# A change to a kernel

A Trainium2 kernel in raw Bass. Each change is traced through the code before it is run; then its result is given, and at the end why.

## The inputs

From the reference program:

~~~python
kernel_name = 'mk_adj_preln_d1_adj_r2_a637f5'
_drawn_inputs = setup_inputs
def setup_inputs(seed: int=0):
    np.random.seed(seed)
    _w = jnp.asarray
    def _rec_inputs():
        import jax
        import jax.numpy as jnp
        _gk = jax.random.key(seed)
        x = -0.0005207 + 1.001 * jax.random.normal(jax.random.fold_in(_gk, 1), (4096, 256), jnp.float32)
        _a = jax.random.bernoulli(jax.random.fold_in(_gk, 2), 0.00390625, (4096, 4096))
        _af = _a.astype(jnp.float32)
        adj = _af
        return (x, adj)
    x, adj = _rec_inputs()
    def _L0_gnn_setup():
        import jax, jax.numpy as jnp
        import numpy as np
        N = 2048
        INPUT_DIM = 256
        KEY_DIM = 64
        OUT_DIM = 256
        N_HEADS = 8
        IDENTITY_BIAS = 0.01
        MASK_VAL = 1e+16
        def _xavier(key, shape, gain=np.sqrt(2.0)):
            std = gain * np.sqrt(2.0 / (shape[-2] + shape[-1]))
            return jax.random.normal(key, shape, dtype=jnp.float32) * np.float32(std)
        key = jax.random.key(seed)
        kx, ka, kk, kq, kv, ko = jax.random.split(key, 6)
        node_matrix = jax.random.normal(kx, (N, INPUT_DIM), dtype=jnp.float32)
        adjacency_matrix = jax.random.bernoulli(ka, 0.01, (N, N)).astype(jnp.float32)
        Wks = _xavier(kk, (N_HEADS, INPUT_DIM, KEY_DIM))
        Wqs = _xavier(kq, (N_HEADS, INPUT_DIM, KEY_DIM))
        Wvs = _xavier(kv, (N_HEADS, INPUT_DIM, KEY_DIM))
        Wo = _xavier(ko, (N_HEADS, KEY_DIM, OUT_DIM))
        return {'node_matrix': node_matrix, 'adjacency_matrix': adjacency_matrix, 'Wks': Wks, 'Wqs': Wqs, 'Wvs': Wvs, 'Wo': Wo}
    _L0_gnn_all = _L0_gnn_setup()
    _L0_gnn_in = {k: v for k, v in _L0_gnn_all.items() if k in ('Wks', 'Wqs', 'Wvs', 'Wo')}
    del _L0_gnn_all
    return {'x': x, 'adj': adj, 'L0_gnn_Wks': _L0_gnn_in['Wks'], 'L0_gnn_Wqs': _L0_gnn_in['Wqs'], 'L0_gnn_Wvs': _L0_gnn_in['Wvs'], 'L0_gnn_Wo': _L0_gnn_in['Wo']}
def setup_inputs(seed=0):
    import zlib
    import numpy as np
    out = dict(_drawn_inputs(seed))
    spreads = {}
    factors = {}
    for name, (base, spread) in spreads.items():
        noise = np.random.default_rng([zlib.crc32(name.encode()), seed]).standard_normal(out[name].shape)
        drawn = base * np.exp(spread * noise) if base else spread * noise
        out[name] = jnp.asarray(drawn.astype(out[name].dtype))
    for name, factor in factors.items():
        out[name] = (out[name] * factor).astype(out[name].dtype)
    return out
~~~

## The kernel

This version passes the check below. Parts that the changes do not touch are left out, as marked.

~~~python
from contextlib import ExitStack
import concourse.bass as bass
from concourse import mybir
from concourse.alu_op_type import AluOpType as ALU
ACT = mybir.ActivationFunctionType
AX_X = mybir.AxisListType.X
F32 = mybir.dt.float32
F32R = mybir.dt.float32r
BF16 = mybir.dt.bfloat16
N, D, HEADS, KD = 4096, 256, 8, 64
P = 128
DC = D // P
GROUP = 4
GROUPS = HEADS // GROUP
QT = 2
QW = QT * P
PAIRS = N // QW
STEPS = PAIRS * GROUP
MT = N // P
SLOT = 1024
SPT = N // SLOT
SLOTS = QT * SPT
LATE = 16
LC = N - LATE * P
TS = (MT - LATE) // 2
QUAD = P // 32
HALVES = 2
SP_MOVES = [[((j - d) % QUAD, j) for j in range(2 * half, 2 * half + 2) for d in (1, 3)] for half in range(HALVES)]
POOL_MOVES = [[((j - d) % QUAD, j) for j in range(2 * half, 2 * half + 2) for d in (0, 2)] for half in range(HALVES)]
MOVED = 16 * len(SP_MOVES[0])
OWN_EVERY = SLOT // QW
RING = 4
BANK = 512
CH = 512
CR = CH // P
NC = N // CH
XB = 4
EARLY = NC // 2
ADJ_BEHIND = (NC - 3, NC - 1)
EPS = 1e-5
SCALE = float(KD) ** -0.5
IDENTITY_BIAS = 0.01
MASK_VAL = 1e16
LOWEST = -3.0e38
PIECES = [(LC, N), (0, SLOT), (SLOT, LC)]
NE = len(PIECES)
START = 1
PT_START = 2
def count(i, h, per, extra):
    return i * (GROUP * per) + (h * per + extra)
def staged_in(j):
    return divmod(j - SPT, HALVES)
def ring_used(s):
    if s >= RING:
        return s - RING + 1 + RING
    return [b for b in range(TS) if b % RING == s][-1] + 1 - TS + RING
def wait_apart(engine, sem, value, passed):
    engine.wait_ge(sem, value)
    engine.sem_inc(passed, 1)
def group_programs(nc, sem, g, before, x, hT, adj, bias, Wk, Wq, Wv, Wo, base, result, t, ahead):
    (K2, V, S, B, PT, QH, QL, hq, wq, wq_first, wo, O, Oodd, RB, acc, res, ident, notI, diag, mx, negm, sums, den, rden,
     stats, mv, rstd, half, xb, hc, wk, wv, psS, psT, psO, psP, rden_scratch, ones_set, consts) = t
    norm = g == 0
    if not norm:
        late_used_before, late_moved_before, late_sent_before, slot_masked_before, projected_before, o_summed_before, head_added_before, bias_kept_before, pt_free_before, project_before, next_w_before, next_h_before = before
# ... lines 66 to 75 left out
     v_act, v_dve) = (sem(f"{s}{g}") for s in (
         "w_in", "wv_in", "wqf_in", "wq_in", "wo_in", "half_set", "stat1", "aggr", "var_ready", "rstd_ready", "normed", "x_transposed", "h_ready",
         "k_proj", "v_proj", "k_hi", "k_lo", "v_act", "v_dve"))
    hq_in, base_in, stored = sem(f"hq_in{g}"), sem(f"base_in{g}"), sem(f"stored{g}")
    dve_passed, pool_passed = sem(f"dve_passed{g}"), sem(f"pool_passed{g}")
# ... lines 81 to 87 left out
     late_transposed, late_used, odd_copied, o_summed, rden_stored, rden_in) = (
        sem(f"{s}{g}") for s in (
            "bias_conv", "bias_ready", "q_proj", "q_hi", "q_lo", "scores_ready", "slot_masked", "row_ready",
            "probs_ready", "transposed", "pt_act", "pt_free", "o_ready", "projected", "summed", "den_ready",
            "head_added", "late_transposed", "late_used", "odd_copied", "o_summed",
            "rden_stored", "rden_in"))
    def wait_taken(engine, i, h, s):
        engine.wait_ge(pt_act, count(i, h, TS, s + 1 + PT_START))
    def T1(h):
        return S[:, (h + 1) % 2, 1, N - QT * LATE * P:N].rearrange("p (q n) -> p q n", q=QT)
    def last_step(i, h):
        return (i, h - 1) if h else (i - 1, GROUP - 1)
    def late_blocks(h, q, qi, qj):
# ... lines 101 to 103 left out
    def steps(engine, body):
        for h in range(GROUP):
            body(0, h, True, True, h > 0)
        with engine.Fori(1, PAIRS - 1) as i:
            for h in range(GROUP):
                body(i, h, True, True, True)
        for h in range(GROUP):
            body(PAIRS - 1, h, h + 1 < GROUP, h + 2 < GROUP, True)
    def project(pe, i, h):
        pe.wait_ge(o_ready, count(i, h, 1, 1 + START))
        pe.wait_ge(head_added, count(i, h, 1, START - 1))
        for q in range(QT):
            last = nc.tensor.matmul(psP[:, q * D:(q + 1) * D], O[:, q * P:(q + 1) * P], wo[:, h // 2, :], start=True, stop=True)
        last.then_inc(projected, 2)
    def keys(pe, n):
        if norm:
# ... lines 120 to 145 left out
    def sync_program(sp):
        def load_hq(i):
            sp.dma_start(hq[:, :, :], hT[:, :, bass.ds(i * QW, QW)]).then_inc(hq_in, 16)
        def load_x(n):
            sp.dma_start(xb[n % XB], x_v[n:n + 1, :, :, :].rearrange("a p r d -> p (a r) d")).then_inc(x_in[n % XB], 16)
        def load_h(n):
            sp.dma_start(hc[n], hT[:, :, n * CH:(n + 1) * CH]).then_inc(h_in[n], 16)
        def store_h(n):
            sp.wait_ge(h_ready, n + 1)
            sp.dma_start(hT[:, :, n * CH:(n + 1) * CH], hc[n]).then_inc(h_out[n % XB], 16)
        def load_weights(w, dst, arrived):
            for c in range(DC):
                sp.dma_start(dst[:, c, :].rearrange("p (h k) -> p h k", k=KD),
                             w[heads, c * P:(c + 1) * P, :].rearrange("h p k -> p h k")).then_inc(arrived, 16)
# ... lines 160 to 163 left out
        def load_bias(i, q, k):
            rows = bias[bass.ds(i * QW + q * P, P), k * SLOT:(k + 1) * SLOT]
            sp.dma_start(B[:, q, k * SLOT:(k + 1) * SLOT], rows).then_inc(adj_in[q][k], 16)
        def next_bias(i, q, k):
            sp.wait_ge(slot_masked, count(i, 0, SLOTS, q * SPT + k + 1 - SLOTS))
            load_bias(i, q, k)
        def keep_bias(i, q, half):
            sp.wait_ge(bias_ready, i * SLOTS + SLOTS)
            cols = slice(half * (N // 2), (half + 1) * (N // 2))
            sp.dma_start(bias[bass.ds(i * QW + q * P, P), cols], B[:, q, cols]).then_inc(bias_kept[q], 16)
        def first_rows():
            load_x(0)
# ... lines 176 to 189 left out
            for b in range(XB):
                sp.wait_ge(h_out[b], 16 * (NC // XB))
        def rows_again():
            sp.wait_ge(late_used_before, STEPS)
            sp.wait_ge(pt_free_before, RING + STEPS * TS)
            load_weights(Wv, wv, wv_in)
            for n in range(EARLY, NC):
                load_h(n)
            for q in range(QT):
                for half in range(HALVES):
                    sp.wait_ge(late_moved_before[q][half], MOVED * STEPS)
                    sp.wait_ge(late_sent_before[q][half], MOVED * STEPS)
            load_weights(Wq, wq_first, wqf_in)
            load_hq(0)
            sp.wait_ge(projected_before, STEPS + START)
            load_output_weights()
            for q in range(QT):
                sp.wait_ge(bias_kept_before[q], 32 * PAIRS)
                for k in range(SPT):
                    sp.wait_ge(slot_masked_before, SLOTS * STEPS + q * SPT + k + 1 - SLOTS)
                    load_bias(0, q, k)
        if norm:
            first_rows()
        else:
            rows_again()
        sp.wait_ge(k_proj, NC * (GROUP // 2))
        load_weights(Wq, wq, wq_in)
        sp.sem_inc(rden_stored, 16 * START)
# ... lines 218 to 223 left out
        def step(i, h, nxt, nxt2, prev):
            more = not (isinstance(i, int) and i == PAIRS - 1)
            bias_step = more and not norm and h == GROUP - 2
            move_late(i, h, 0)
            if bias_step:
                for k in range(2):
                    next_bias(i + 1, 0, k)
            move_late(i, h, 1)
            if bias_step:
                for k in range(2, SPT):
                    next_bias(i + 1, 0, k)
                for k in range(2):
                    next_bias(i + 1, 1, k)
            if norm and h < QT:
                keep_bias(i, h, 0)
            sp.wait_ge(den_ready, count(i, h, 1, 1))
            sp.dma_start(rden_scratch[h % 2], rden[:, :]).then_inc(rden_stored, 16)
            sp.wait_ge(rden_stored, count(i, h, 16, 16 + 16 * START))
            sp.wait_ge(o_ready, count(i, h, 1, START))
            sp.dma_start(RB[:, :], rden_scratch[h % 2].rearrange("p q -> (p q)").partition_broadcast(KD)).then_inc(rden_in, 16)
            if bias_step:
                for k in range(2, SPT):
                    next_bias(i + 1, 1, k)
            if norm and h < QT:
                keep_bias(i, h, 1)
            if h == 1 and more:
                sp.wait_ge(q_proj, count(i, 4, 1, 0))
                load_hq(i + 1)
        steps(sp, step)
    def gpsimd_program(pool):
        def load_adj(i, q, k, first=False):
            if not first:
                if k == 0:
                    wait_apart(pool, bias_kept[q], i * 32, pool_passed)
                pool.wait_ge(slot_masked, count(i, 0, SLOTS, q * SPT + k + 1 - SLOTS))
            rows = adj[bass.ds(i * QW + q * P, P), k * SLOT:(k + 1) * SLOT]
            pool.dma_start(B[:, q, k * SLOT:(k + 1) * SLOT], rows).then_inc(adj_in[q][k], 16)
        def convert(i, q, k, own_slot):
            wait_apart(pool, adj_in[q][k], i * 16 + 16, pool_passed)
            part = B[:, q, k * SLOT:(k + 1) * SLOT]
            done = nc.gpsimd.tensor_scalar(part, part, -1.0, MASK_VAL / SCALE, ALU.add, ALU.mult)
            if k == own_slot:
                done.then_inc(bias_conv, 1)
                pool.wait_ge(bias_conv, i * QT + q + 1)
                own = B[:, q, bass.ds(i * QW + q * P, P)]
                done = nc.gpsimd.tensor_tensor(own, own, notI[:, :], ALU.mult)
            done.then_inc(bias_ready, 1)
        def move_late(i, h, q):
            wait_apart(pool, late_transposed, count(i, h, QT, q + 1), pool_passed)
            for half in range(HALVES):
                for qi, qj in POOL_MOVES[half]:
                    src, dst = late_blocks(h, q, qi, qj)
                    pool.dma_start(dst, src).then_inc(late_sent[q][half], 16)
        def load_base(i):
            pool.dma_start(acc[:, :, :], base[bass.ds(i * QW, QW), :].rearrange("(a p) d -> p a d", p=P)).then_inc(base_in, 16)
        def store(i):
            pool.wait_ge(head_added, count(i, GROUP - 1, 1, 1 + START))
            pool.dma_start(result[bass.ds(i * QW, QW), :].rearrange("(a p) d -> p a d", p=P), res[:, :, :]).then_inc(stored, 16)
        def inverse_deviation(n):
            pool.wait_ge(var_ready, n + 1)
            nc.gpsimd.tensor_tensor(rstd[:, n % XB, :], mv[:, n % XB, :, 1], half[:, :], ALU.pow).then_inc(rstd_ready, 1)
        def load_next_group(chunks):
            pool.wait_ge(late_used, STEPS - 1)
            if 0 in chunks:
                for c in range(DC):
                    pool.dma_start(wk[:, c, :].rearrange("p (h k) -> p h k", k=KD),
                                   Wk[(g + 1) * GROUP:(g + 2) * GROUP, c * P:(c + 1) * P, :].rearrange("h p k -> p h k")).then_inc(next_w, 16)
            for n in chunks:
                pool.dma_start(hc[n], hT[:, :, n * CH:(n + 1) * CH]).then_inc(next_h[n], 16)
        def constants():
            nc.gpsimd.memset(ident[:, :], 0.0).then_inc(ones_set, 1)
            nc.gpsimd.memset(notI[:, :], 1.0).then_inc(ones_set, 1)
            nc.gpsimd.memset(diag[:, :], 0.0).then_inc(ones_set, 1)
            pool.wait_ge(ones_set, 3)
            for m, fill in ((ident, 1.0), (notI, 0.0), (diag, IDENTITY_BIAS)):
                nc.gpsimd.affine_select(out=m[:, :], in_=m[:, :], compare_op=ALU.not_equal, fill=fill, base=0,
                                        pattern=[[-1, P]], channel_multiplier=1).then_inc(consts, 1)
            pool.wait_ge(consts, 3)
        pool.sem_inc(res_free, START)
        if norm:
            constants()
            pool.wait_ge(half_set, 1)
            for n in range(NC):
                inverse_deviation(n)
# ... lines 308 to 314 left out
        def step(i, h, more, prev, own_slot):
            adj_step, adj_rest = more and norm and h == GROUP - 2, more and norm and h == GROUP - 1
            move_late(i, h, 0)
            if adj_step:
                for k in range(2):
                    load_adj(i + 1, 0, k)
            if adj_rest:
                for k in range(2):
                    convert(i + 1, 1, k, own_slot)
            if not more and h == GROUP - 1 and g + 1 < GROUPS:
                load_next_group(range(1))
            move_late(i, h, 1)
            if adj_step:
                for k in range(2, SPT):
                    load_adj(i + 1, 0, k)
                for k in range(2):
                    load_adj(i + 1, 1, k)
            if prev and h == 1:
                store(i - 1)
                load_base(i)
            if prev and h == 2:
                pool.wait_ge(stored, i * 16)
                pool.sem_inc(res_free, 1)
            if adj_step:
                for k in range(2):
                    convert(i + 1, 0, k, own_slot)
                for k in range(2, SPT):
                    load_adj(i + 1, 1, k)
                for k in range(2, SPT):
                    convert(i + 1, 0, k, own_slot)
            if adj_rest:
                for k in range(2, SPT):
                    convert(i + 1, 1, k, own_slot)
# ... lines 348 to 352 left out
                    step(i, h, True, True, own_slot)
        for h in range(GROUP):
            step(PAIRS - 1, h, False, True, 0)
        if g + 1 < GROUPS:
            load_next_group(range(1, EARLY))
        store(PAIRS - 1)
        pool.wait_ge(stored, 16 * PAIRS)
    def tensor_program(pe):
        def transpose_x(n):
# ... lines 362 to 367 left out
            last.then_inc(x_transposed, 1)
        def value_rows(n, halves=((0, v_act), (1, v_dve))):
            if n == 0:
                pe.wait_ge(wv_in, 16 * DC)
                if not norm:
                    pe.wait_ge(o_summed_before, STEPS + START)
                    pe.wait_ge(head_added_before, STEPS + START)
            for u, read in halves:
                if n:
                    pe.wait_ge(read, n)
                if n == EARLY and u == 1:
                    pe.wait_ge(q_lo, 2)
                for a in range(2):
                    m = 2 * u + a
                    for c in range(DC):
                        last = nc.tensor.matmul(psV[u][:, a * 256:(a + 1) * 256], hc[n][:, c, m * P:(m + 1) * P],
                                                wv[:, c, :], start=(c == 0), stop=(c == DC - 1))
                last.then_inc(v_proj, 1)
        def query(i, h, wait_hq, free, weights=wq):
            if wait_hq:
                pe.wait_ge(hq_in, i * 16 + 16)
            pe.wait_ge(q_lo, count(i, h, 1, 0))
            if not free:
                pe.wait_ge(head_added, count(i, h, 1, START - 4))
            for c in range(DC):
                last = nc.tensor.matmul(psP[:, 0:QW], weights[:, c, h * KD:(h + 2) * KD], hq[:, c, :],
                                        start=(c == 0), stop=(c == DC - 1))
            last.then_inc(q_proj, 2)
        def scores(i, h, j, first=False):
            q, k = divmod(j, SPT)
            if j == 0:
                pe.wait_ge(q_hi, count(i, h, 1, 1))
                pe.wait_ge(q_lo, count(i, h, 1, 1))
            if not (first and j < 2):
                pe.wait_ge(slot_masked, count(i, h, SLOTS, j - 1))
            for part, hi in ((QH, True), (QL, False)):
                for b in range(SLOT // BANK):
                    col = k * SLOT + b * BANK
                    last = nc.tensor.matmul(psS[j % 2][:, b * BANK:(b + 1) * BANK], part[:, h, q * P:(q + 1) * P],
                                            K2[:, h, col:col + BANK], start=hi, stop=not hi)
            last.then_inc(scores_ready, 1)
        def transposes(i, h, s):
            for e, (first_key, _) in enumerate(PIECES):
                if first_key == 2 * s * P:
                    pe.wait_ge(probs_ready, count(i, h, QT * NE, NE + e + 1))
            wait_taken(pe, i, h, s - 2)
            for a in range(2):
                for q in range(QT):
                    col = (2 * s + a) * P
                    last = nc.tensor.transpose(psT[s % 2][:, a * QW + q * P:a * QW + (q + 1) * P],
                                               S[:, h % 2, q, col:col + P], ident[:, :])
            last.then_inc(transposed, 1)
        def values(i, h, s):
            wait_taken(pe, i, h, s)
            if s == 0:
                pe.wait_ge(o_summed, count(i, h, 1, START))
            for a in range(2):
                last = nc.tensor.matmul(psO[a * KD:(a + 1) * KD, 0:QW], V[:, 2 * s + a, h * KD:(h + 1) * KD],
                                        PT[:, s % RING, a * QW:(a + 1) * QW], start=(s == 0), stop=(s == TS - 1))
            last.then_inc(pt_free, 1)
        def values_late(i, h, tiles):
            if tiles[0] == 0:
                for q in range(QT):
                    for half in range(HALVES):
                        pe.wait_ge(late_moved[q][half], count(i, h, MOVED, MOVED))
                        pe.wait_ge(late_sent[q][half], count(i, h, MOVED, MOVED))
            PTL = S[:, h % 2, :, LC:N].rearrange("p q (i m a) -> p m q i a", i=QUAD, a=32)
            for m in tiles:
                half_ = m % 2
                last = nc.tensor.matmul(psO[half_ * KD:(half_ + 1) * KD, 0:QW], V[:, MT - LATE + m, h * KD:(h + 1) * KD],
                                        PTL[:, m, :, :, :], start=False, stop=False)
            if tiles[-1] == LATE - 1:
                last.then_inc(late_used, 1)
        def step(i, h, nxt, nxt2, prev):
            i1, h1 = (i, h + 1) if h + 1 < GROUP else (i + 1, 0)
            i2, h2 = (i, h + 2) if h + 2 < GROUP else (i + 1, h + 2 - GROUP)
            for s in range(4):
                transposes(i, h, s)
                if nxt:
                    scores(i1, h1, 2 + s)
                if s == 1 and isinstance(i, int) and i == h == 0:
                    pe.wait_ge(v_dve, NC)
                if s == 1 and nxt2 and h % 2 == 0:
                    query(i2, h2, h2 == 0, isinstance(i, int) and i == 0 and h == 0)
            if isinstance(i, int) and i == h == 0:
                pe.wait_ge(v_act, NC)
            for s in range(4):
                values(i, h, s)
            for s in range(4, 6):
                transposes(i, h, s)
                if nxt:
                    scores(i1, h1, 2 + s)
            transposes(i, h, 6)
            transposes(i, h, 7)
            if nxt2:
                scores(i2, h2, 0)
            if prev and h % 2 == 0:
                if nxt2:
                    pe.wait_ge(q_lo, count(i2, h2, 1, 2))
                project(pe, *last_step(i, h))
            if nxt2:
                scores(i2, h2, 1)
            if not nxt and g + 1 < GROUPS:
                ahead[g + 1, "PE"](pe)
            values_late(i, h, range(LATE))
            for s in range(4, TS):
                values(i, h, s)
        pe.sem_inc(pt_free, RING)
        pe.sem_inc(projected, START)
        if norm:
            pe.wait_ge(consts, 3)
# ... lines 479 to 481 left out
        for n in range(NC):
# ... lines 483 to 492 left out
            if n == EARLY + 1:
                pe.wait_ge(wqf_in, 16 * DC)
                pe.wait_ge(v_dve, EARLY)
                query(0, 0, True, True, wq_first)
        value_rows(EARLY, ((0, v_act),))
        pe.wait_ge(k_lo, NC * GROUP - GROUP // 2)
        scores(0, 0, 0, True)
        pe.wait_ge(k_lo, NC * GROUP)
# ... lines 501 to 516 left out
    def scalar_program(act):
        def relu(n):
            act.wait_ge(x_transposed, n + 1)
            for c in range(DC):
                last = nc.scalar.activation(hc[n][:, c, :], psT[c][:, :], ACT.Relu)
            last.then_inc(h_ready, 1)
        def value_rows(n):
            act.wait_ge(v_proj, 2 * n + 1)
            nc.scalar.activation(V[:, n * CR:n * CR + 2, :], psV[0][:, :].rearrange("p (a n) -> p a n", a=2),
                                 ACT.Copy).then_inc(v_act, 1)
        def query_hi(i, h):
            act.wait_ge(q_proj, count(i, h, 1, 2))
            for e in range(2):
                for half_ in range(2):
                    last = nc.scalar.activation(QH[half_ * KD:(half_ + 1) * KD, h + e, :], psP[e * KD:(e + 1) * KD, 0:QW],
                                                ACT.Copy)
            last.then_inc(q_hi, 2)
        def exps(i, h, q, e):
            if e == 0:
                act.wait_ge(row_ready, count(i, h, QT, q + 1))
            part = S[:, h % 2, q, PIECES[e][0]:PIECES[e][1]]
            nc.scalar.activation(part, part, ACT.Exp, bias=negm[:, h % 2, q:q + 1],
                                 accum_out=sums[:, h % 2, q, e:e + 1]).then_inc(probs_ready, 1)
        def take_slot(i, h, s):
            act.wait_ge(transposed, count(i, h, TS, s + 1))
            act.wait_ge(pt_free, count(i, h, TS, ring_used(s)))
            nc.scalar.activation(PT[:, s % RING, :], psT[s % 2][:, :], ACT.Copy).then_inc(pt_act, 1)
        def step(i, h, nxt, nxt2, prev):
            i1, h1 = (i, h + 1) if h + 1 < GROUP else (i + 1, 0)
            i2, h2 = (i, h + 2) if h + 2 < GROUP else (i + 1, h + 2 - GROUP)
            take_slot(i, h, 0)
            exps(i, h, 1, NE - 1)
            take_slot(i, h, 1)
            take_slot(i, h, 2)
            if nxt2 and h % 2 == 0:
                query_hi(i2, h2)
            take_slot(i, h, 3)
            if nxt:
                exps(i1, h1, 0, 0)
            take_slot(i, h, 4)
            if nxt:
                exps(i1, h1, 0, 1)
            take_slot(i, h, 5)
            if nxt:
                exps(i1, h1, 0, 2)
            take_slot(i, h, 6)
            take_slot(i, h, 7)
            if nxt:
                exps(i1, h1, 1, 0)
                exps(i1, h1, 1, 1)
            if not nxt and g + 1 < GROUPS:
                ahead[g + 1, "ACT"](act)
            act.wait_ge(pt_free, count(i, h, TS, TS + RING))
            act.wait_ge(o_ready, count(i, h, 1, START))
            nc.scalar.activation(Oodd[:, :], psO[KD:2 * KD, 0:QW], ACT.Copy).then_inc(odd_copied, 1)
        if norm:
            relu(0)
        for n in range(NC):
# ... lines 575 to 582 left out
            if n == EARLY + 1:
                query_hi(0, 0)
        act.sem_inc(pt_act, PT_START)
        value_rows(EARLY)
        value_rows(EARLY + 1)
        exps(0, 0, 0, 0)
        exps(0, 0, 0, 1)
        value_rows(EARLY + 2)
        exps(0, 0, 0, 2)
        exps(0, 0, 1, 0)
        exps(0, 0, 1, 1)
        value_rows(EARLY + 3)
        steps(act, step)
    def vector_program(dve):
        def statistics(n):
            b = n % XB
            dve.wait_ge(x_in[b], 16 * (n // XB + 1))
            for r in range(CR):
                nc.vector.bn_stats(stats[:, b, r, :], xb[b][:, r, :]).then_inc(stat1, 1)
            dve.wait_ge(stat1, (n + 1) * CR)
            for r in range(CR):
                nc.vector.bn_aggr(mv[:, b, r, :], stats[:, b, r, :]).then_inc(aggr, 1)
            dve.wait_ge(aggr, (n + 1) * CR)
            nc.vector.tensor_scalar(mv[:, b, :, 1], mv[:, b, :, 1], EPS, None, ALU.add).then_inc(var_ready, 1)
        def normalise(n):
            b = n % XB
            dve.wait_ge(rstd_ready, n + 1)
            for r in range(CR):
                nc.vector.tensor_scalar(xb[b][:, r, :], xb[b][:, r, :], mv[:, b, r, 0:1], rstd[:, b, r:r + 1],
                                        ALU.subtract, ALU.mult).then_inc(normed, 1)
        def value_rows(n):
            dve.wait_ge(v_proj, 2 * n + 2)
            nc.vector.tensor_copy(V[:, n * CR + 2:n * CR + 4, :],
                                  psV[1][:, :].rearrange("p (a n) -> p a n", a=2)).then_inc(v_dve, 1)
        def query_lo(i, h, e):
            dve.wait_ge(q_hi, count(i, h, 1, 2))
            for half_ in range(2):
                rows = slice(half_ * KD, (half_ + 1) * KD)
                last = nc.vector.tensor_tensor(QL[rows, h + e, :], psP[e * KD:(e + 1) * KD, 0:QW],
                                               QH.bitcast(F32)[rows, h + e, :], ALU.subtract)
            last.then_inc(q_lo, 1)
        def mask(i, h, j, first=False):
            q, k = divmod(j, SPT)
            if h == 0 and norm:
                dve.wait_ge(bias_ready, i * SLOTS + (j + 1))
            if h == 0 and not norm:
                dve.wait_ge(adj_in[q][k], i * 16 + 16)
            if not first and j >= SPT:
                tq, half = staged_in(j)
                dve.wait_ge(late_moved[tq][half], count(i, h, MOVED, 0))
                dve.wait_ge(late_sent[tq][half], count(i, h, MOVED, 0))
            wait_apart(dve, scores_ready, count(i, h, SLOTS, j + 1), dve_passed)
            part = S[:, h % 2, q, k * SLOT:(k + 1) * SLOT]
            nc.vector.tensor_tensor_reduce(out=part, in0=psS[j % 2][:, :], in1=B[:, q, k * SLOT:(k + 1) * SLOT],
                                           scale=SCALE, scalar=LOWEST, op0=ALU.add, op1=ALU.max,
                                           accum_out=mx[:, h % 2, q, k:k + 1]).then_inc(slot_masked, 1)
            if k == SPT - 1:
                dve.wait_ge(slot_masked, count(i, h, SLOTS, j + 1))
                own = S[:, h % 2, q, bass.ds(i * QW + q * P, P)]
                nc.vector.tensor_tensor(own, own, diag[:, :], ALU.add)
                nc.vector.tensor_reduce(negm[:, h % 2, q:q + 1], mx[:, h % 2, q, :], AX_X, ALU.max,
                                        negate=True).then_inc(row_ready, 1)
        def transpose_late(i, h, q, before):
            dve.wait_ge(probs_ready, count(i, h, QT * NE, q * NE + 1))
            if before:
                if q == 0:
                    dve.wait_ge(transposed, count(i, h, TS, 0))
                else:
                    dve.wait_ge(late_used, count(i, h, 1, 0))
            src = S[:, h % 2, q, LC:N].rearrange("p (n b) -> p n b", b=32)
            dst = T1(h)[:, q, :].rearrange("p (j m a) -> p m j a", j=QUAD, a=32)
            nc.vector.transpose(dst, src).then_inc(late_transposed, 1)
        def denominators(i, h):
            dve.wait_ge(probs_ready, count(i, h, QT * NE, QT * NE))
            nc.vector.tensor_reduce(den[:, :], sums[:, h % 2, :, :], AX_X, ALU.add).then_inc(summed, 1)
            dve.wait_ge(summed, count(i, h, 1, 1))
            dve.wait_ge(rden_stored, count(i, h, 16, 16 * START))
            nc.vector.reciprocal(rden[:, :], den[:, :]).then_inc(den_ready, 1)
        def sum_halves(i, h):
            dve.wait_ge(odd_copied, count(i, h, 1, 1))
            nc.vector.tensor_tensor(Oodd[:, :], psO[0:KD, 0:QW], Oodd[:, :], ALU.add).then_inc(o_summed, 1)
            dve.wait_ge(o_summed, count(i, h, 1, 1 + START))
            dve.wait_ge(rden_in, count(i, h, 16, 16))
            dve.wait_ge(projected, count(i, h, 1, START - h % 2))
            half_ = h % 2
            nc.vector.tensor_tensor(O[half_ * KD:(half_ + 1) * KD, :].rearrange("k (q p) -> k q p", q=QT),
                                    Oodd[:, :].rearrange("k (q p) -> k q p", q=QT),
                                    RB[:, :].rearrange("k (p q) -> k q p", q=QT), ALU.mult).then_inc(o_ready, 1)
        def add_heads(i, h):
            dve.wait_ge(projected, count(i, h, 1, 1 + START))
            if h == GROUP - 1:
                dve.wait_ge(res_free, i + START)
            if h == 1:
                dve.wait_ge(base_in, i * 16 + 16)
            else:
                dve.wait_ge(head_added, count(i, h, 1, START - 1))
            dst = res if h == GROUP - 1 else acc
            nc.vector.tensor_tensor(dst[:, :, :], psP[:, :].rearrange("p (q d) -> p q d", q=QT), acc[:, :, :],
                                    ALU.add).then_inc(head_added, 2)
        def step(i, h, nxt, nxt2, prev):
            i1, h1 = (i, h + 1) if h + 1 < GROUP else (i + 1, 0)
            i2, h2 = (i, h + 2) if h + 2 < GROUP else (i + 1, h + 2 - GROUP)
            if nxt:
                mask(i1, h1, 2)
                mask(i1, h1, 3)
            if prev:
                sum_halves(*last_step(i, h))
            if nxt:
                mask(i1, h1, 4)
                mask(i1, h1, 5)
            if nxt2 and h % 2 == 0:
                query_lo(i2, h2, 0)
                query_lo(i2, h2, 1)
            denominators(i, h)
            if h % 2 and not (isinstance(i, int) and i == 0 and h == 1):
                add_heads(*((i, 1) if h == 3 else (i - 1, 3)))
            if nxt:
                mask(i1, h1, 6)
                mask(i1, h1, 7)
            if nxt:
                transpose_late(i1, h1, 0, True)
            if nxt2:
                mask(i2, h2, 0)
                mask(i2, h2, 1)
            if nxt:
                transpose_late(i1, h1, 1, True)
        if norm:
            nc.vector.memset(half[:, :], -0.5).then_inc(half_set, 1)
            statistics(0)
            normalise(0)
# ... lines 713 to 728 left out
                    query_lo(0, 0, e)
        dve.sem_inc(head_added, START)
        dve.sem_inc(o_summed, START)
        dve.sem_inc(o_ready, START)
        if norm:
            dve.wait_ge(consts, 3)
            for b in range(XB):
                dve.wait_ge(h_out[b], 16 * (NC // XB))
        for n in range(SLOTS // 2 - 1):
            mask(0, 0, 2 * n, first=True)
            mask(0, 0, 2 * n + 1, first=True)
            if n == 2:
                transpose_late(0, 0, 0, False)
            value_rows(EARLY + n)
        mask(0, 0, 6, first=True)
        mask(0, 0, 7, first=True)
        mask(0, 1, 0)
        mask(0, 1, 1)
        value_rows(EARLY + 3)
        transpose_late(0, 0, 1, False)
        steps(dve, step)
        if g + 1 < GROUPS:
            ahead[g + 1, "DVE"](dve)
        sum_halves(PAIRS - 1, GROUP - 1)
        add_heads(PAIRS - 1, GROUP - 1)
    return ((sync_program, gpsimd_program, tensor_program, scalar_program, vector_program),
            (late_used, late_moved, late_sent, slot_masked, projected, o_summed, head_added, bias_kept, pt_free,
             lambda pe: project(pe, PAIRS - 1, GROUP - 1), next_w, next_h))
def build(nc, x, adj, Wk, Wq, Wv, Wo, out):
    hT = nc.dram_tensor("hT_scratch", [P, DC, N], F32, kind="Internal").ap()
    bias = nc.dram_tensor("bias_scratch", [N, N], BF16, kind="Internal").ap()
    rden_scratch = nc.dram_tensor("rden_scratch", [2, P, QT], F32, kind="Internal").ap()
    partial = nc.dram_tensor("partial_scratch", [N, D], F32, kind="Internal").ap()
    with ExitStack() as ctx:
        def sb(name, shape, dt=F32):
            return ctx.enter_context(nc.sbuf_tensor(name, shape, dt))
        def sem(name):
            return ctx.enter_context(nc.semaphore(name))
        K2 = sb("K2", [P, GROUP, N], F32R)
        V = sb("V", [P, MT, GROUP * KD])
        S = sb("S", [P, 2, QT, N])
        B = sb("B", [P, QT, N], BF16)
        PT = sb("PT", [P, RING, 2 * QW])
        QH = sb("QH", [P, GROUP, QW], F32R)
        QL = sb("QL", [P, GROUP, QW], F32R)
        hq = sb("hq", [P, DC, QW])
        wq = sb("wq", [P, DC, GROUP * KD])
        wo = sb("wo", [P, GROUP // 2, D])
        O = sb("O", [P, QW])
        Oodd = sb("Oodd", [KD, QW])
        RB = sb("RB", [KD, QW])
        acc = sb("acc", [P, QT, D])
        res = sb("res", [P, QT, D])
        ident = sb("ident", [P, P])
        notI = sb("notI", [P, P], BF16)
        diag = sb("diag", [P, P])
        mx = sb("mx", [P, 2, QT, SPT])
        negm = sb("negm", [P, 2, QT])
# ... lines 787 to 793 left out
        psS = [ctx.enter_context(nc.psum_tensor(f"psS{j}", [P, SLOT], F32)) for j in range(2)]
        psT = [ctx.enter_context(nc.psum_tensor(f"psT{j}", [P, BANK], F32)) for j in range(2)]
        psO = ctx.enter_context(nc.psum_tensor("psO", [P, BANK], F32))
        psP = ctx.enter_context(nc.psum_tensor("psP", [P, BANK], F32))
# ... lines 798 to 805 left out
        programs, before, ahead = [], None, {}
# ... lines 807 to 812 left out
            def _(sp):
                for sync_program, _, _, _, _ in programs:
                    sync_program(sp)
            @block.gpsimd
            def _(pool):
                for _, gpsimd_program, _, _, _ in programs:
                    gpsimd_program(pool)
# ... lines 820 to 831 left out
def kernel(x, adj, L0_gnn_Wks, L0_gnn_Wqs, L0_gnn_Wvs, L0_gnn_Wo):
# ... lines 833 to 837 left out
    for name, a in (("x", x), ("adj", adj), ("Wk", L0_gnn_Wks), ("Wq", L0_gnn_Wqs), ("Wv", L0_gnn_Wvs), ("Wo", L0_gnn_Wo)):
        a = np.ascontiguousarray(a)
        arrays[f"in_{name}"] = a
        args.append(nc.dram_tensor(f"in_{name}", a.shape, mybir.dt.from_np(a.dtype), kind="ExternalInput").ap())
    out = nc.dram_tensor("out", [N, D], F32, kind="ExternalOutput").ap()
# ... lines 843 to 846 left out
~~~

## The check

Each version is built for the chip and then run in the instruction-level simulator with its race detector on. The run must end, and the outputs must be finite and agree with the reference within bounds. A version can fail by a data race, a semaphore race, a deadlock, NaN or inf, wrong values, a read of memory that it has not written, or a refusal by the build. The simulator fills memory that was never written with NaN and refuses most reads of bytes that still belong to an earlier tile.

## Change 1, to the kernel above

~~~diff
--- before.py
+++ after.py
@@ -44,16 +44,15 @@
 LOWEST = -3.0e38
 PIECES = [(LC, N), (0, SLOT), (SLOT, LC)]
 NE = len(PIECES)
+EXP_ORDER = [(0, 0), (0, 1), (1, 0), (1, 1), (0, 2), (1, 2)]
+def exps_done(q, e):
+    return EXP_ORDER.index((q, e)) + 1
 START = 1
 PT_START = 2
 def count(i, h, per, extra):
     return i * (GROUP * per) + (h * per + extra)
 def staged_in(j):
     return divmod(j - SPT, HALVES)
-def ring_used(s):
-    if s >= RING:
-        return s - RING + 1 + RING
-    return [b for b in range(TS) if b % RING == s][-1] + 1 - TS + RING
 def wait_apart(engine, sem, value, passed):
     engine.wait_ge(sem, value)
     engine.sem_inc(passed, 1)
@@ -91,6 +90,11 @@
             "probs_ready", "transposed", "pt_act", "pt_free", "o_ready", "projected", "summed", "den_ready",
             "head_added", "late_transposed", "late_used", "odd_copied", "o_summed",
             "rden_stored", "rden_in"))
+    def PT_of(h, s):
+        if s < RING:
+            return PT[:, s, :]
+        first = (s - RING) * 2 * QW
+        return S[:, h % 2, 0, first:first + 2 * QW]
     def wait_taken(engine, i, h, s):
         engine.wait_ge(pt_act, count(i, h, TS, s + 1 + PT_START))
     def T1(h):
@@ -191,7 +195,7 @@
                 sp.wait_ge(h_out[b], 16 * (NC // XB))
         def rows_again():
             sp.wait_ge(late_used_before, STEPS)
-            sp.wait_ge(pt_free_before, RING + STEPS * TS)
+            sp.wait_ge(pt_free_before, TS + STEPS * TS)
             load_weights(Wv, wv, wv_in)
             for n in range(EARLY, NC):
                 load_h(n)
@@ -240,7 +244,8 @@
             sp.dma_start(rden_scratch[h % 2], rden[:, :]).then_inc(rden_stored, 16)
             sp.wait_ge(rden_stored, count(i, h, 16, 16 + 16 * START))
             sp.wait_ge(o_ready, count(i, h, 1, START))
-            sp.dma_start(RB[:, :], rden_scratch[h % 2].rearrange("p q -> (p q)").partition_broadcast(KD)).then_inc(rden_in, 16)
+            rows = slice(0, KD) if norm else slice(h % 2 * KD, (h % 2 + 1) * KD)
+            sp.dma_start(RB[rows, :], rden_scratch[h % 2].rearrange("p q -> (p q)").partition_broadcast(KD)).then_inc(rden_in, 16)
             if bias_step:
                 for k in range(2, SPT):
                     next_bias(i + 1, 1, k)
@@ -282,8 +287,17 @@
         def inverse_deviation(n):
             pool.wait_ge(var_ready, n + 1)
             nc.gpsimd.tensor_tensor(rstd[:, n % XB, :], mv[:, n % XB, :, 1], half[:, :], ALU.pow).then_inc(rstd_ready, 1)
+        def sum_and_scale(i, h):
+            rows = slice(h % 2 * KD, (h % 2 + 1) * KD)
+            wait_apart(pool, odd_copied, count(i, h, 1, 1 + START), pool_passed)
+            nc.gpsimd.tensor_tensor(O[rows, :], O[rows, :], Oodd[rows, :], ALU.add).then_inc(o_summed, 1)
+            wait_apart(pool, o_summed, count(i, h, 1, 1 + START), pool_passed)
+            wait_apart(pool, rden_in, count(i, h, 16, 16), pool_passed)
+            own = O[rows, :].rearrange("k (q p) -> k q p", q=QT)
+            nc.gpsimd.tensor_tensor(own, own, RB[rows, :].rearrange("k (p q) -> k q p", q=QT), ALU.mult).then_inc(o_ready, 1)
+            wait_apart(pool, o_ready, count(i, h, 1, 1 + START), pool_passed)
         def load_next_group(chunks):
-            pool.wait_ge(late_used, STEPS - 1)
+            pool.wait_ge(pt_free, STEPS * TS)
             if 0 in chunks:
                 for c in range(DC):
                     pool.dma_start(wk[:, c, :].rearrange("p (h k) -> p h k", k=KD),
@@ -300,6 +314,8 @@
                                         pattern=[[-1, P]], channel_multiplier=1).then_inc(consts, 1)
             pool.wait_ge(consts, 3)
         pool.sem_inc(res_free, START)
+        if not norm:
+            pool.sem_inc(o_ready, START)
         if norm:
             constants()
             pool.wait_ge(half_set, 1)
@@ -329,6 +345,8 @@
                     load_adj(i + 1, 0, k)
                 for k in range(2):
                     load_adj(i + 1, 1, k)
+            if not norm and (prev or h):
+                sum_and_scale(*last_step(i, h))
             if prev and h == 1:
                 store(i - 1)
                 load_base(i)
@@ -353,6 +371,8 @@
                     step(i, h, True, True, own_slot)
         for h in range(GROUP):
             step(PAIRS - 1, h, False, True, 0)
+        if not norm:
+            sum_and_scale(PAIRS - 1, GROUP - 1)
         if g + 1 < GROUPS:
             load_next_group(range(1, EARLY))
         store(PAIRS - 1)
@@ -409,7 +429,7 @@
         def transposes(i, h, s):
             for e, (first_key, _) in enumerate(PIECES):
                 if first_key == 2 * s * P:
-                    pe.wait_ge(probs_ready, count(i, h, QT * NE, NE + e + 1))
+                    pe.wait_ge(probs_ready, count(i, h, QT * NE, max(exps_done(q, e) for q in range(QT))))
             wait_taken(pe, i, h, s - 2)
             for a in range(2):
                 for q in range(QT):
@@ -420,10 +440,13 @@
         def values(i, h, s):
             wait_taken(pe, i, h, s)
             if s == 0:
-                pe.wait_ge(o_summed, count(i, h, 1, START))
+                if norm:
+                    pe.wait_ge(o_summed, count(i, h, 1, START))
+                else:
+                    pe.wait_ge(odd_copied, count(i, h, 1, START))
             for a in range(2):
                 last = nc.tensor.matmul(psO[a * KD:(a + 1) * KD, 0:QW], V[:, 2 * s + a, h * KD:(h + 1) * KD],
-                                        PT[:, s % RING, a * QW:(a + 1) * QW], start=(s == 0), stop=(s == TS - 1))
+                                        PT_of(h, s)[:, a * QW:(a + 1) * QW], start=(s == 0), stop=(s == TS - 1))
             last.then_inc(pt_free, 1)
         def values_late(i, h, tiles):
             if tiles[0] == 0:
@@ -441,24 +464,35 @@
         def step(i, h, nxt, nxt2, prev):
             i1, h1 = (i, h + 1) if h + 1 < GROUP else (i + 1, 0)
             i2, h2 = (i, h + 2) if h + 2 < GROUP else (i + 1, h + 2 - GROUP)
-            for s in range(4):
+            transposes(i, h, 0)
+            transposes(i, h, 1)
+            if nxt:
+                scores(i1, h1, 2)
+            transposes(i, h, 2)
+            if nxt:
+                scores(i1, h1, 3)
+            if isinstance(i, int) and i == h == 0:
+                pe.wait_ge(v_dve, NC)
+            if nxt2 and h % 2 == 0:
+                query(i2, h2, h2 == 0, isinstance(i, int) and i == 0 and h == 0)
+            for s in (3, 4):
                 transposes(i, h, s)
                 if nxt:
-                    scores(i1, h1, 2 + s)
-                if s == 1 and isinstance(i, int) and i == h == 0:
-                    pe.wait_ge(v_dve, NC)
-                if s == 1 and nxt2 and h % 2 == 0:
-                    query(i2, h2, h2 == 0, isinstance(i, int) and i == 0 and h == 0)
+                    scores(i1, h1, s + 1)
+            transposes(i, h, 5)
+            for s in (6, 7):
+                transposes(i, h, s)
+                if nxt:
+                    scores(i1, h1, s)
             if isinstance(i, int) and i == h == 0:
                 pe.wait_ge(v_act, NC)
             for s in range(4):
                 values(i, h, s)
-            for s in range(4, 6):
-                transposes(i, h, s)
-                if nxt:
-                    scores(i1, h1, 2 + s)
-            transposes(i, h, 6)
-            transposes(i, h, 7)
+            if not nxt and g + 1 < GROUPS:
+                ahead[g + 1, "PE"](pe)
+            values_late(i, h, range(LATE))
+            for s in range(4, TS):
+                values(i, h, s)
             if nxt2:
                 scores(i2, h2, 0)
             if prev and h % 2 == 0:
@@ -467,12 +501,7 @@
                 project(pe, *last_step(i, h))
             if nxt2:
                 scores(i2, h2, 1)
-            if not nxt and g + 1 < GROUPS:
-                ahead[g + 1, "PE"](pe)
-            values_late(i, h, range(LATE))
-            for s in range(4, TS):
-                values(i, h, s)
-        pe.sem_inc(pt_free, RING)
+        pe.sem_inc(pt_free, TS)
         pe.sem_inc(projected, START)
         if norm:
             pe.wait_ge(consts, 3)
@@ -539,8 +568,9 @@
                                  accum_out=sums[:, h % 2, q, e:e + 1]).then_inc(probs_ready, 1)
         def take_slot(i, h, s):
             act.wait_ge(transposed, count(i, h, TS, s + 1))
-            act.wait_ge(pt_free, count(i, h, TS, ring_used(s)))
-            nc.scalar.activation(PT[:, s % RING, :], psT[s % 2][:, :], ACT.Copy).then_inc(pt_act, 1)
+            if s < RING:
+                act.wait_ge(pt_free, count(i, h, TS, s + 1))
+            nc.scalar.activation(PT_of(h, s), psT[s % 2][:, :], ACT.Copy).then_inc(pt_act, 1)
         def step(i, h, nxt, nxt2, prev):
             i1, h1 = (i, h + 1) if h + 1 < GROUP else (i + 1, 0)
             i2, h2 = (i, h + 2) if h + 2 < GROUP else (i + 1, h + 2 - GROUP)
@@ -548,27 +578,29 @@
             exps(i, h, 1, NE - 1)
             take_slot(i, h, 1)
             take_slot(i, h, 2)
+            for s in range(3, 6):
+                take_slot(i, h, s)
+            if nxt:
+                exps(i1, h1, 0, 0)
             if nxt2 and h % 2 == 0:
                 query_hi(i2, h2)
-            take_slot(i, h, 3)
-            if nxt:
-                exps(i1, h1, 0, 0)
-            take_slot(i, h, 4)
-            if nxt:
-                exps(i1, h1, 0, 1)
-            take_slot(i, h, 5)
-            if nxt:
-                exps(i1, h1, 0, 2)
             take_slot(i, h, 6)
             take_slot(i, h, 7)
             if nxt:
+                exps(i1, h1, 0, 1)
                 exps(i1, h1, 1, 0)
                 exps(i1, h1, 1, 1)
-            if not nxt and g + 1 < GROUPS:
-                ahead[g + 1, "ACT"](act)
-            act.wait_ge(pt_free, count(i, h, TS, TS + RING))
+            act.wait_ge(pt_free, count(i, h, TS, TS + TS))
             act.wait_ge(o_ready, count(i, h, 1, START))
-            nc.scalar.activation(Oodd[:, :], psO[KD:2 * KD, 0:QW], ACT.Copy).then_inc(odd_copied, 1)
+            if norm:
+                nc.scalar.activation(Oodd[0:KD, :], psO[KD:2 * KD, 0:QW], ACT.Copy).then_inc(odd_copied, 1)
+            else:
+                act.wait_ge(projected, count(i, h, 1, START - h % 2))
+                rows = slice(h % 2 * KD, (h % 2 + 1) * KD)
+                nc.scalar.activation(Oodd[rows, :], psO[KD:2 * KD, 0:QW], ACT.Copy)
+                nc.scalar.activation(O[rows, :], psO[0:KD, 0:QW], ACT.Copy).then_inc(odd_copied, 1)
+            if nxt:
+                exps(i1, h1, 0, 2)
         if norm:
             relu(0)
         for n in range(NC):
@@ -583,14 +615,16 @@
             if n == EARLY + 1:
                 query_hi(0, 0)
         act.sem_inc(pt_act, PT_START)
+        if not norm:
+            act.sem_inc(odd_copied, START)
         value_rows(EARLY)
         value_rows(EARLY + 1)
         exps(0, 0, 0, 0)
         exps(0, 0, 0, 1)
         value_rows(EARLY + 2)
-        exps(0, 0, 0, 2)
         exps(0, 0, 1, 0)
         exps(0, 0, 1, 1)
+        exps(0, 0, 0, 2)
         value_rows(EARLY + 3)
         steps(act, step)
     def vector_program(dve):
@@ -636,14 +670,14 @@
             nc.vector.tensor_tensor_reduce(out=part, in0=psS[j % 2][:, :], in1=B[:, q, k * SLOT:(k + 1) * SLOT],
                                            scale=SCALE, scalar=LOWEST, op0=ALU.add, op1=ALU.max,
                                            accum_out=mx[:, h % 2, q, k:k + 1]).then_inc(slot_masked, 1)
-            if k == SPT - 1:
-                dve.wait_ge(slot_masked, count(i, h, SLOTS, j + 1))
-                own = S[:, h % 2, q, bass.ds(i * QW + q * P, P)]
-                nc.vector.tensor_tensor(own, own, diag[:, :], ALU.add)
-                nc.vector.tensor_reduce(negm[:, h % 2, q:q + 1], mx[:, h % 2, q, :], AX_X, ALU.max,
-                                        negate=True).then_inc(row_ready, 1)
+        def row_done(i, h, q):
+            dve.wait_ge(slot_masked, count(i, h, SLOTS, (q + 1) * SPT))
+            own = S[:, h % 2, q, bass.ds(i * QW + q * P, P)]
+            nc.vector.tensor_tensor(own, own, diag[:, :], ALU.add)
+            nc.vector.tensor_reduce(negm[:, h % 2, q:q + 1], mx[:, h % 2, q, :], AX_X, ALU.max,
+                                    negate=True).then_inc(row_ready, 1)
         def transpose_late(i, h, q, before):
-            dve.wait_ge(probs_ready, count(i, h, QT * NE, q * NE + 1))
+            dve.wait_ge(probs_ready, count(i, h, QT * NE, exps_done(q, 0)))
             if before:
                 if q == 0:
                     dve.wait_ge(transposed, count(i, h, TS, 0))
@@ -660,14 +694,14 @@
             nc.vector.reciprocal(rden[:, :], den[:, :]).then_inc(den_ready, 1)
         def sum_halves(i, h):
             dve.wait_ge(odd_copied, count(i, h, 1, 1))
-            nc.vector.tensor_tensor(Oodd[:, :], psO[0:KD, 0:QW], Oodd[:, :], ALU.add).then_inc(o_summed, 1)
+            nc.vector.tensor_tensor(Oodd[0:KD, :], psO[0:KD, 0:QW], Oodd[0:KD, :], ALU.add).then_inc(o_summed, 1)
             dve.wait_ge(o_summed, count(i, h, 1, 1 + START))
             dve.wait_ge(rden_in, count(i, h, 16, 16))
             dve.wait_ge(projected, count(i, h, 1, START - h % 2))
             half_ = h % 2
             nc.vector.tensor_tensor(O[half_ * KD:(half_ + 1) * KD, :].rearrange("k (q p) -> k q p", q=QT),
-                                    Oodd[:, :].rearrange("k (q p) -> k q p", q=QT),
-                                    RB[:, :].rearrange("k (p q) -> k q p", q=QT), ALU.mult).then_inc(o_ready, 1)
+                                    Oodd[0:KD, :].rearrange("k (q p) -> k q p", q=QT),
+                                    RB[0:KD, :].rearrange("k (p q) -> k q p", q=QT), ALU.mult).then_inc(o_ready, 1)
         def add_heads(i, h):
             dve.wait_ge(projected, count(i, h, 1, 1 + START))
             if h == GROUP - 1:
@@ -685,27 +719,27 @@
             if nxt:
                 mask(i1, h1, 2)
                 mask(i1, h1, 3)
-            if prev:
+                mask(i1, h1, 4)
+                row_done(i1, h1, 0)
+                mask(i1, h1, 5)
+            if prev and norm:
                 sum_halves(*last_step(i, h))
+            denominators(i, h)
             if nxt:
-                mask(i1, h1, 4)
-                mask(i1, h1, 5)
+                mask(i1, h1, 6)
+                mask(i1, h1, 7)
+                row_done(i1, h1, 1)
+                transpose_late(i1, h1, 0, True)
             if nxt2 and h % 2 == 0:
                 query_lo(i2, h2, 0)
                 query_lo(i2, h2, 1)
-            denominators(i, h)
+            if nxt:
+                transpose_late(i1, h1, 1, True)
             if h % 2 and not (isinstance(i, int) and i == 0 and h == 1):
                 add_heads(*((i, 1) if h == 3 else (i - 1, 3)))
-            if nxt:
-                mask(i1, h1, 6)
-                mask(i1, h1, 7)
-            if nxt:
-                transpose_late(i1, h1, 0, True)
             if nxt2:
                 mask(i2, h2, 0)
                 mask(i2, h2, 1)
-            if nxt:
-                transpose_late(i1, h1, 1, True)
         if norm:
             nc.vector.memset(half[:, :], -0.5).then_inc(half_set, 1)
             statistics(0)
@@ -729,7 +763,8 @@
                     query_lo(0, 0, e)
         dve.sem_inc(head_added, START)
         dve.sem_inc(o_summed, START)
-        dve.sem_inc(o_ready, START)
+        if norm:
+            dve.sem_inc(o_ready, START)
         if norm:
             dve.wait_ge(consts, 3)
             for b in range(XB):
@@ -737,11 +772,14 @@
         for n in range(SLOTS // 2 - 1):
             mask(0, 0, 2 * n, first=True)
             mask(0, 0, 2 * n + 1, first=True)
+            if n == 1:
+                row_done(0, 0, 0)
             if n == 2:
                 transpose_late(0, 0, 0, False)
             value_rows(EARLY + n)
         mask(0, 0, 6, first=True)
         mask(0, 0, 7, first=True)
+        row_done(0, 0, 1)
         mask(0, 1, 0)
         mask(0, 1, 1)
         value_rows(EARLY + 3)
@@ -749,7 +787,8 @@
         steps(dve, step)
         if g + 1 < GROUPS:
             ahead[g + 1, "DVE"](dve)
-        sum_halves(PAIRS - 1, GROUP - 1)
+        if norm:
+            sum_halves(PAIRS - 1, GROUP - 1)
         add_heads(PAIRS - 1, GROUP - 1)
     return ((sync_program, gpsimd_program, tensor_program, scalar_program, vector_program),
             (late_used, late_moved, late_sent, slot_masked, projected, o_summed, head_added, bias_kept, pt_free,
@@ -775,8 +814,8 @@
         wq = sb("wq", [P, DC, GROUP * KD])
         wo = sb("wo", [P, GROUP // 2, D])
         O = sb("O", [P, QW])
-        Oodd = sb("Oodd", [KD, QW])
-        RB = sb("RB", [KD, QW])
+        Oodd = sb("Oodd", [P, QW])
+        RB = sb("RB", [P, QW])
         acc = sb("acc", [P, QT, D])
         res = sb("res", [P, QT, D])
         ident = sb("ident", [P, P])
~~~

### Trace

1. The hunks, in diff order.
 - Constants: `EXP_ORDER` and `exps_done` renumber `probs_ready`; `ring_used` goes.
 - `PT_of`: slots 4 to 7 move into `S[:, h % 2, 0, 0:2048]`.
 - SP: `pt_free_before` threshold; `RB` rows by head parity in the second group.
 - Pool: `sum_and_scale` (`O`, `Oodd`, `RB`, `o_summed`, `o_ready`); `load_next_group` waits on `pt_free`; a starting `o_ready`.
 - PE: transposes wait on `exps_done`; `values` waits on `odd_copied` when not `norm`; step reordered; `pt_free` starts at TS.
 - ACT: `take_slot` waits, step order, `Oodd`/`O` copies, `odd_copied` start; the call `ahead[g + 1, "ACT"](act)` is removed.
 - DVE: `row_done` split from `mask`; step reordered; `sum_halves` only for `norm`.
 - `Oodd`, `RB` become `[P, QW]`.

2. `exps_done`. The order is (0,0)=1, (0,1)=2, (1,0)=3, (1,1)=4, (0,2)=5, (1,2)=6. ACT issues the first five for the next head in that order (in the prologue as well), and (1,2) after `take_slot(i, h, 0)`. Transposes wait for 4 at s=0 and 6 at s=4. `transpose_late` waits for 1 and 3. Every count matches its piece.

3. Does `PT_of` overwrite probabilities still needed? Slot 4 covers columns 0 to 511, read by transposes 0 and 1; slot 7 covers 1536 to 2047, read by transposes 6 and 7. `act.wait_ge(transposed, count(i, h, TS, s + 1))` gives 5 and 8 transposes, so these reads are complete. T1 lies at q=1 and does not meet the slots.

4. Does the mask two heads on overwrite slots 4 to 7 before `values` reads them? `mask(i2, h2, 0)` waits for `scores_ready`, and PE now issues `scores(i2, h2, 0)` after `values(i, h, 7)`. The Trainium skill states that matmuls complete in program order, which closes this.

5. `pt_free`. It starts at 8. For step t, slot s<4 needs 8t+s+1, which is the value after `values` of slot s in step t-1. At t=0 the need is at most 4. The end-of-step wait, `count(i, h, TS, TS + TS)`, is 8t+16, reached after all eight values of step t. `load_next_group` waits for STEPS*8, meaning all values of STEPS-1 steps.

6. Does the steady PE/ACT/DVE order lock? PE passes transposes 0 and 1, scores 2, transposes 2 (slot 0 taken), scores 3, the query, then transposes 3 and 4. `row_done(i1, h1, 0)` follows mask 4, whose scores follow transposes 3. ACT takes slots 3 to 5 before `exps(i1, h1, 0, 0)`; transposes 5 needs only slot 3, and transposes 6 slot 4. Masks 6 and 7 follow, then `row_done` for q=1, and ACT's exp of (1,0). `transpose_late` for q=1 needs `values_late`, which PE reaches without that transpose. `project` needs `q_lo`, which follows `query_hi` and `transpose_late` for q=0. No cycle appears for steps that have a next head.

7. Is `row_done` too early after mask 4? Its wait, `(q + 1) * SPT`, is 4 for q=0 and 8 for q=1; one in-order engine makes those increments, so the row's four masks are done. Its `negm` target was last read by exps that `denominators` of the prior step waited for.

8. `sum_and_scale`. Its operands are all SBUF, legal for Pool; the three tensors share rows by parity. ACT writes both inputs and increments `odd_copied` on the second copy, Pool waits for 1+START+t, then its own `o_summed`, then `rden_in`. ACT rewrites `O` only after `projected`, START - h % 2, and its `o_ready` wait requires the previous head. `values` at s=0 needs START+t of `odd_copied`, starting at 1. SP's `RB` write waits for all earlier `o_ready`. The counts close.

9. The removed ACT call. In the last step of group 0, PE still runs `if not nxt and g + 1 < GROUPS: ahead[g + 1, "PE"](pe)`, and DVE still runs `ahead[g + 1, "DVE"](dve)` after its steps. ACT formerly ran `ahead[g + 1, "ACT"](act)` in that same step, before the `pt_free` wait. Is it moved elsewhere? The changed ACT step goes from the exps directly to `act.wait_ge(pt_free, count(i, h, TS, TS + TS))`, then the copy. Nothing follows `steps(act, step)` before `def vector_program`. No added line of the diff contains the call, and the left-out lines are unchanged.

10. What is lost? The bodies of the `ahead` entries and of `keys`, `keys_hi` and `keys_lo` are left out, so their exact lines cannot be quoted. The printed counts show the chain: semaphores `k_proj`, `k_hi`, `k_lo`, and `pe.wait_ge(k_lo, NC * GROUP)`, which is 32, before the first scores of a group. Pool's `load_next_group` loads `wk` and `hc[0]` to `hc[3]` for this early projection, while `rows_again` loads only chunks 4 to 7 later. The early chunks' key projection is therefore the work done ahead, with PE multiplying, ACT forming the high part and DVE the low part from it.

11. Run on step STEPS-1 of group 0. PE finishes `values` 0 to 3 and enters its part for chunks 0 to 3. ACT never runs its part, and waits for `pt_free` of 8(STEPS-1)+16, which needs values 4 to 7, placed behind PE's ahead work. If PE must have any high part taken out of PSUM before reuse, PE and ACT stop against each other here. If PE gets through, DVE's ahead part waits for `k_hi` increments that ACT has not made; group 1's remaining ACT loop supplies only the later ones. Even then `k_lo` falls short of 32.

12. Remaining places. Allocation growth is 2 KiB per partition (`Oodd` and `RB` already occupy all partitions' bytes, so none in fact). The `norm` path uses `Oodd[0:KD]` and `RB[0:KD]`, consistent with its writers.

13. The weight lies on steps 9 to 11: ACT's share of the next group's early keys has no caller, while its partners on PE and DVE are still called and wait. It is met on every schedule at the end of group 0. Group 0 and the new slots in `S` close before that. The forecast is a hang; the reservation is that the `ahead` bodies are left out.

Verdict before the run: it deadlocks (chance of passing: 5 in 100).

### Result

The version deadlocked.

~~~text
DeadlockException: Deadlock detected!
simulate(): machine quiescent with 21 timeline(s) still parked — deadlock:
  core 0 I-2235: parked on SemWait { wait: SyncWait { sync_type: semaphore, id: 245, ant_name: Some("late_transposed1"), wait_mode: sem_ge_imm, wait_value: Some(1), wait_reg: None }, receive_overhead_ns: 8 }
  core 0 I-518: parked on SemWait { wait: SyncWait { sync_type: semaphore, id: 245, ant_name: Some("late_transposed1"), wait_mode: sem_ge_imm, wait_value: Some(1), wait_reg: None }, receive_overhead_ns: 0 }
  core 0 I-5407: parked on SemWait { wait: SyncWait { sync_type: semaphore, id: 201, ant_name: Some("k_lo1"), wait_mode: sem_ge_imm, wait_value: Some(30), wait_reg: None }, receive_overhead_ns: 12 }
  core 0 I-7943: parked on SemWait { wait: SyncWait { sync_type: semaphore, id: 199, ant_name: Some("v_proj1"), wait_mode: sem_ge_imm, wait_value: Some(11), wait_reg: None }, receive_overhead_ns: 8 }
  core 0 I-9718: parked on SemWait { wait: SyncWait { sync_type: semaphore, id: 200, ant_name: Some("k_hi1"), wait_mode: sem_ge_imm, wait_value: Some(29), wait_reg: None }, receive_overhead_ns: 7 }
[cut]
~~~

## Trying a fix

Step 9 found it: ACT's step lost `ahead[g + 1, "ACT"](act)`. The `k_hi1` wait for 29 and the `k_lo1` wait for 30 stay short in group 1, likely by one chunk's four increments; `late_transposed1` and `v_proj1` park behind them. The message is cut.

~~~diff
--- before.py
+++ after.py
@@ -591,4 +591,6 @@
                 exps(i1, h1, 1, 0)
                 exps(i1, h1, 1, 1)
+            if not nxt and g + 1 < GROUPS:
+                ahead[g + 1, "ACT"](act)
             act.wait_ge(pt_free, count(i, h, TS, TS + TS))
             act.wait_ge(o_ready, count(i, h, 1, START))
~~~

The call runs once, in the last step of group 0, after slot 7 is taken and before the `pt_free` wait that needs PE's values behind its own ahead work. PE, ACT and DVE then meet as before the change, and the missing increments return. No space or starting count changes. The risk is a second fault in group 1, whose `sum_and_scale` and Pool handshakes the hang kept from running; their printed counts close. Chance of passing: 85 in 100.

The patched version passed the check.

The run confirms that restoring ACT's call ends the hang, with the new order, the slots in `S` and Pool's `sum_and_scale` all kept. The patch cures the fault and gives up no part of the change. How many increments were missing, one chunk's four in the try, stays a guess at the left-out `ahead` bodies. No other printed place needs mending. The patched version was not run on a chip.

## Why change 1 failed

The rule comes from the code and the message: a threshold above all reachable increments is never met. Before the change, ACT's own call in the last step of group 0 supplied the share that the later counts include. The Trainium skill's page "Debugging Trainium Hangs" lists unsatisfiable semaphore waits as a cause, so a chip would hang too (not run).

The trace in hindsight. Step 9 decided it. False: step 10, "32, before the first scores of a group": `scores(0, 0, 0, True)` follows the wait for 30, and the wait for 32 comes after it. Step 11, "chunks 0 to 3" as PE's work done ahead was a guess, taken from step 10's `hc[0]` to `hc[3]`; the parked `k_hi1` 29 and `load_next_group(range(1))` point to one chunk. Step 12, "growth is 2 KiB per partition": zero, as its own bracket concedes. Step 13, "at the end of group 0": the call is missing there, but the parked waits belong to the second group, so step 11's earlier stop did not happen. Steps 10 and 11 rested on left-out `ahead` bodies. The pass of the patched version, which restores only the call, agrees with steps 2 to 8.

To carry over. When a reordered engine program drops a call that other engines still make their share of, list the removed calls one by one and total the semaphore increments against the later thresholds.
